# A change to a kernel

A Trainium2 kernel in raw Bass. Each change is traced through the code before it is run; then its result is given, and at the end why.

## The reference

~~~python
import numpy as np
import jax
import jax.numpy as jnp
def _softmax(x, axis=-1):
    return jax.nn.softmax(x, axis=axis)
def _gelu(x):
    return jax.nn.gelu(x, approximate=True)
def _silu(x):
    return jax.nn.silu(x)
def _sigmoid(x):
    return jax.nn.sigmoid(x)
def _layernorm(x, axis=-1, eps=1e-05):
    m = jnp.mean(x, axis=axis, keepdims=True)
    v = jnp.var(x, axis=axis, keepdims=True)
    return (x - m) / jnp.sqrt(v + eps)
def _scatter_add(tgt, idx, src, axis=0):
    return tgt.at[idx].add(src)
def _segment_sum(src, seg, n):
    return jax.ops.segment_sum(src, seg, n)
kernel_name = 'mk_xattn_ffn_d1_seqx_r8_5c8827'
def setup_inputs(seed: int=0):
    np.random.seed(seed)
    _w = jnp.asarray
    def _rec_inputs():
        import jax
        import jax.numpy as jnp
        _rk = jax.random.key(seed)
        x = -0.0003929 + 0.9999 * jax.random.normal(jax.random.fold_in(_rk, 1), (1, 1024, 128), jnp.float32)
        _lenS = 1024 - jax.random.randint(jax.random.fold_in(_rk, 7), (1,), 0, max(1, 1024 // 4) + 1, jnp.int32)
        _lenS2 = 6404 - jax.random.randint(jax.random.fold_in(_rk, 8), (1,), 0, max(1, 6404 // 4) + 1, jnp.int32)
        _ctx_1024P = jax.random.normal(jax.random.fold_in(_rk, 11), (1, 16, 128), jnp.float32)
        _ctx_1024c = jax.random.dirichlet(jax.random.fold_in(_rk, 511), 0.3 * jnp.ones((16,), jnp.float32), (1, 6404))
        _ctx_1024t = jnp.einsum('bsk,bkd->bsd', _ctx_1024c, _ctx_1024P)
        _ctx_1024t = _ctx_1024t * jax.lax.rsqrt(jnp.mean(jnp.square(_ctx_1024t)) + 1e-12) * 0.953939
        ctx_1024 = -1.39393e-06 + 0.999914 * (_ctx_1024t + 0.3 * jax.random.normal(jax.random.fold_in(_rk, 611), (1, 6404, 128), jnp.float32))
        return (x, ctx_1024)
    x, ctx_1024 = _rec_inputs()
    def _L0_xattn_setup():
        import jax, jax.numpy as jnp
        import numpy as np
        B, C_LEN, Q_LEN, D = (8, 256, 64, 128)
        key = jax.random.key(seed)
        ks = jax.random.split(key, 10)
        scale = 1.0 / np.sqrt(D)
        return {'c': jax.random.normal(ks[0], (B, C_LEN, D), dtype=jnp.float32), 'q': jax.random.normal(ks[1], (B, Q_LEN, D), dtype=jnp.float32), 'w_cq': jax.random.normal(ks[2], (D,), dtype=jnp.float32) * scale, 'b_cq': jax.random.normal(ks[3], (), dtype=jnp.float32) * scale, 'w_c': jax.random.normal(ks[4], (D,), dtype=jnp.float32) * scale, 'b_c': jax.random.normal(ks[5], (), dtype=jnp.float32) * scale, 'w_q': jax.random.normal(ks[6], (D,), dtype=jnp.float32) * scale, 'b_q': jax.random.normal(ks[7], (), dtype=jnp.float32) * scale, 'W_l': jax.random.normal(ks[8], (D, 4 * D), dtype=jnp.float32) * (1.0 / np.sqrt(4 * D)), 'b_l': jax.random.normal(ks[9], (D,), dtype=jnp.float32) * (1.0 / np.sqrt(4 * D))}
    _L0_xattn_all = _L0_xattn_setup()
    _L0_xattn_in = {k: v for k, v in _L0_xattn_all.items() if k in ('w_cq', 'b_cq', 'w_c', 'b_c', 'w_q', 'b_q', 'W_l', 'b_l')}
    del _L0_xattn_all
    def _L0_ffn_setup():
        import jax, jax.numpy as jnp
        import numpy as np
        B, S, H, F, E = (4, 256, 128, 512, 8)
        key = jax.random.key(seed)
        ks = jax.random.split(key, 8)
        s = 1.0 / np.sqrt(H)
        sf = 1.0 / np.sqrt(F)
        return {'x': jax.random.normal(ks[0], (B, S, H), jnp.float32), 'wr': jax.random.uniform(ks[1], (H, E), jnp.float32, -s, s), 'br': jax.random.uniform(ks[2], (E,), jnp.float32, -s, s), 'w1': jax.random.uniform(ks[3], (E, H, F), jnp.float32, -s, s), 'b1': jax.random.uniform(ks[4], (E, F), jnp.float32, -s, s), 'w2': jax.random.uniform(ks[5], (E, F, H), jnp.float32, -sf, sf), 'b2': jax.random.uniform(ks[6], (E, H), jnp.float32, -sf, sf)}
    _L0_ffn_all = _L0_ffn_setup()
    _L0_ffn_in = {k: v for k, v in _L0_ffn_all.items() if k in ('wr', 'br', 'w1', 'b1', 'w2', 'b2')}
    del _L0_ffn_all
    return {'x': x, 'ctx_1024': ctx_1024, 'L0_xattn_w_cq': _L0_xattn_in['w_cq'], 'L0_xattn_b_cq': _L0_xattn_in['b_cq'], 'L0_xattn_w_c': _L0_xattn_in['w_c'], 'L0_xattn_b_c': _L0_xattn_in['b_c'], 'L0_xattn_w_q': _L0_xattn_in['w_q'], 'L0_xattn_b_q': _L0_xattn_in['b_q'], 'L0_xattn_W_l': _L0_xattn_in['W_l'], 'L0_xattn_b_l': _L0_xattn_in['b_l'], 'L0_ffn_wr': _L0_ffn_in['wr'], 'L0_ffn_br': _L0_ffn_in['br'], 'L0_ffn_w1': _L0_ffn_in['w1'], 'L0_ffn_b1': _L0_ffn_in['b1'], 'L0_ffn_w2': _L0_ffn_in['w2'], 'L0_ffn_b2': _L0_ffn_in['b2']}
def reference(x, ctx_1024, L0_xattn_w_cq, L0_xattn_b_cq, L0_xattn_w_c, L0_xattn_b_c, L0_xattn_w_q, L0_xattn_b_q, L0_xattn_W_l, L0_xattn_b_l, L0_ffn_wr, L0_ffn_br, L0_ffn_w1, L0_ffn_b1, L0_ffn_w2, L0_ffn_b2):
    import jax
    import jax.numpy as jnp
    def _L0_xattn_ref(c, q, w_cq, b_cq, w_c, b_c, w_q, b_q, W_l, b_l):
        import jax, jax.numpy as jnp
        import numpy as np
        B, C_LEN, Q_LEN, D = (8, 256, 64, 128)
        cq = jnp.einsum('bcd,bqd,d->bcq', c, q, w_cq) + b_cq
        s = (c @ w_c + b_c)[:, :, None] + (q @ w_q + b_q)[:, None, :] + cq
        a = jax.nn.softmax(s, axis=2)
        c2q_att = jnp.einsum('bcq,bqd->bcd', a, q)
        b_att = jax.nn.softmax(jnp.max(s, axis=2), axis=1)
        q2c_att = jnp.einsum('bc,bcd->bd', b_att, c)[:, None, :]
        x = jnp.concatenate([c, c2q_att, c * c2q_att, c * q2c_att], axis=-1)
        z = x @ W_l.T + b_l
        return z
    def _L0_ffn_ref(x, wr, br, w1, b1, w2, b2):
        import jax, jax.numpy as jnp
        import numpy as np
        B, S, H, F, E = (4, 256, 128, 512, 8)
        scores = jnp.einsum('bsh,he->bse', x, wr) + br
        expert_id = jnp.argmax(scores, axis=-1)
        h = jnp.einsum('bsh,ehf->ebsf', x, w1) + b1[:, None, None, :]
        h = jax.nn.gelu(h, approximate=False)
        y = jnp.einsum('ebsf,efh->ebsh', h, w2) + b2[:, None, None, :]
        one_hot = jax.nn.one_hot(expert_id, E, dtype=x.dtype)
        out = jnp.einsum('ebsh,bse->bsh', y, one_hot)
        return out
    x = x + _L0_xattn_ref(_layernorm(x, axis=-1), ctx_1024, L0_xattn_w_cq, L0_xattn_b_cq, L0_xattn_w_c, L0_xattn_b_c, L0_xattn_w_q, L0_xattn_b_q, L0_xattn_W_l, L0_xattn_b_l)
    x = x + _L0_ffn_ref(_layernorm(x, axis=-1), L0_ffn_wr, L0_ffn_br, L0_ffn_w1, L0_ffn_b1, L0_ffn_w2, L0_ffn_b2)
    return x
_drawn_inputs = setup_inputs
def setup_inputs(seed=0):
    import zlib
    import numpy as np
    out = dict(_drawn_inputs(seed))
    spreads = {}
    factors = {'L0_ffn_b1': 3.742}
    for name, (base, spread) in spreads.items():
        noise = np.random.default_rng([zlib.crc32(name.encode()), seed]).standard_normal(out[name].shape)
        drawn = base * np.exp(spread * noise) if base else spread * noise
        out[name] = jnp.asarray(drawn.astype(out[name].dtype))
    for name, factor in factors.items():
        out[name] = (out[name] * factor).astype(out[name].dtype)
    return out
~~~

## The kernel

This version passes the check below. Parts that the changes do not touch are left out, as marked.

~~~python
import concourse.bass as bass
from concourse import mybir
from contextlib import ExitStack
import math
F32 = mybir.dt.float32
F16 = mybir.dt.float16
I32 = mybir.dt.int32
ACT = mybir.ActivationFunctionType
ALU = mybir.AluOpType
AX = mybir.AxisListType
P = 128
def build(nc, x, ctxT, ctx, w_cq, w_c, w_q, b3, wlT, b_l, wr, br, w1, b1, w2, b2, out):
    N, D = x.shape
    Q = ctx.shape[0]
    E, _, F = w1.shape
    T = N // P
    QT = -(-Q // P)
    QF = Q // P
    QTAIL = Q - QF * P
    QP = QT * P
    FC = F // P
    CH = 512
    NCH = -(-Q // CH)
    GR = 2 * CH
    NG = -(-Q // GR)
    TW = GR // P
    TAILP = QP - (NG - 1) * GR
    GS = 16.0
    LIFT = 14 * math.log(2.0)
    EPS = 1e-5
    NB = T + E - 1
    ROUTE_CONSTS = 17
    ROW = 2 * D + 1
    NOWHERE = 1 << 20
    RING = 3
    XRE = E * F + (F + D) + (F + D) // 2
    LAG = 4
    def cols(k, size):
        return k * size, min((k + 1) * size, Q)
    def tiles(e):
        return range(e * TW, min((e + 1) * TW, QT))
    es = ExitStack()
    with es:
        def sb(name, shape, dt=F32):
            return es.enter_context(nc.sbuf_tensor(name, shape, dt))
        def sem(name):
            return es.enter_context(nc.semaphore(name))
# ... lines 48 to 53 left out
        w2p = sb("w2p", [P, 2, E * F], F16)
        qTh = sb("qTh", [P, Q], F16)
        qTl = sb("qTl", [P, Q], F16)
        qn = sb("qn", [P, QT, 2, D], F16)
        S = sb("S", [P, Q])
# ... lines 59 to 61 left out
        PT = sb("PT", [P, 2 * QT, P], F16)
# ... lines 63 to 82 left out
        wl = sb("wl", [P, 4, D])
# ... lines 84 to 100 left out
        before = sb("before", [P, P], F16)
        ones16 = sb("ones16", [P, P], F16)
        iota_e = sb("iota_e", [P, E])
        ints = sb("ints", [P, NB * E], I32)
        kedge = sb("kedge", [P, E, T])
        slot_no = sb("slot_no", [P, NB, E])
        tri = sb("tri", [P, E, E])
        token = sb("token", [P, T], I32)
        ids = sb("ids", [P, RING], I32)
        aT, caT = S[:, 0:N], S[:, N:2 * N]
        pay = S[:, 2 * N:2 * N + T * ROW].rearrange("p (t w) -> p t w", w=ROW)
        at = [0]
        def carve(n, dt=F32):
            at[0] += n
            return S[:, at[0] - n:at[0]].bitcast(dt) if dt != F32 else S[:, at[0] - n:at[0]]
        xblk = carve(RING * D).rearrange("p (r d) -> p r d", d=D)
        rest = carve(NB * (D + 1)).rearrange("p (b w) -> p b w", w=D + 1)
        hf = carve(RING * F).rearrange("p (r f) -> p r f", f=F)
        at[0] = 2 * N + T * ROW
        more = carve(E * T).rearrange("p (a b) -> p a b", b=T)
        rank = carve(T * E).rearrange("p (a b) -> p a b", b=E)
        rsc = carve(T * E).rearrange("p (a b) -> p a b", b=E)
        cand = carve(T * E).rearrange("p (a b) -> p a b", b=E)
        past = carve(NB * E).rearrange("p (a b) -> p a b", b=E)
        oneh = carve(T * E // 2, F16).rearrange("p (a b) -> p a b", b=E)
        nblk, sblk, eblk = carve(E), carve(E), carve(E)
        posf, rmx, bexpf = carve(T), carve(T), carve(NB)
        pos, bexp = carve(T, I32), carve(NB, I32)
        empty = Phl[:, 2, :, :].rearrange("p a w -> p (a w)").bitcast(F32)[:, 0:ROW]
        Pc = Phl[:, :, :, :].rearrange("p r a w -> p (r a w)")
        hp = Pc[:, 0:RING * 2 * F].rearrange("p (r a f) -> p r a f", r=RING, a=2)
        xTp = Pc[:, RING * 2 * F:RING * 2 * F + RING * 2 * P].rearrange("p (r a w) -> p r a w", r=RING, a=2)
        x2n = pay[:, :, 0:D]
        x1 = pay[:, :, D:2 * D]
        x2T = Pf[:, 0, 0:N]
        yf = stageT[:, 0:RING * D].rearrange("p (r d) -> p r d", d=D)
# ... lines 137 to 140 left out
        psS = [es.enter_context(nc.psum_tensor(f"psS{i}", [P, GR], F32)) for i in range(3)]
        psX = es.enter_context(nc.psum_tensor("psX", [P, CH], F32))
        psT = [psS[2][:, 0:CH], psS[2][:, CH:GR], psX]
        psO = es.enter_context(nc.psum_tensor("psO", [P, CH], F32))
# ... lines 145 to 155 left out
        w2_landed = sem("w2_landed")
# ... lines 157 to 169 left out
        scores_in_psum = sem("scores_in_psum")
# ... lines 171 to 173 left out
        exp_done = sem("exp_done")
        pT_landed = [sem(f"pT_landed{e}") for e in range(NG)]
        high_done = sem("high_done")
        low_done = sem("low_done")
# ... lines 178 to 191 left out
        caT_ready = sem("caT_ready")
# ... lines 193 to 222 left out
        y_ready = sem("y_ready")
        y_landed = [sem(f"y_landed{i}") for i in range(RING)]
        xs = nc.dram_tensor("rows_by_expert", [NB * P, ROW], F32).ap()
        block = es.enter_context(nc.Block())
        psH = [psS[i][:, 0:CH] for i in range(RING)]
        psY = [psS[i][:, CH:CH + 2 * D] for i in range(RING)]
        psXT = [psX, psO, psX]
        H = T // 2
        GROUPS = ((0, H), (H, T - 1), (T - 1, T))
        aT_psum = [psS[2][:, 0:CH], psS[2][:, CH:GR], psO[:, 0:P]]
        z_psum = [psS[0][:, 0:CH], psS[1][:, 0:CH], psO[:, P:P + D]]
        x2T_psum = [psS[2][:, 0:CH], psS[2][:, CH:GR]]
        router_psum = psS[0][:, CH:CH + T * E]
        rank_psum, count_psum = psS[0][:, 0:T * E], psS[1][:, 0:E]
        POOL_LOW = (3, 5)
        DVE_LOW = [n for n in range(NG) if n not in POOL_LOW]
        def ctx_rows(n):
            j0, j1 = n * 8, min(n * 8 + 8, QT)
            return stageN[:, j0 * D:j1 * D].rearrange("p (j d) -> p j d", d=D), j0, j1
        LOW_POOL = (3,)
        LOW_DVE = [e for e in range(NG) if e not in LOW_POOL]
        def wait_low(eng, t, e):
            if e in LOW_POOL:
                eng.wait_ge(low_pool_done, t * len(LOW_POOL) + LOW_POOL.index(e) + 1)
            else:
                eng.wait_ge(low_done, t * len(LOW_DVE) + LOW_DVE.index(e) + 1)
        def piece(e):
            n, w = len(tiles(e)), cols(e, GR)[1] - e * GR
            buf = Phl[:, e % 3, :, :] if e < NG - 1 else Ptail[:, :, :]
            return (buf.rearrange("p a w -> p (a w)"), buf[:, 0, 0:w], buf[:, 1, 0:w],
                    PT[:, 2 * e * TW:2 * e * TW + 2 * n, :])
        @block.sync
        def _(sp):
            sp.dma_start(x_sb[:, :, :], x.rearrange("(t p) d -> p t d", p=P)).then_inc(x_landed, 16)
            for n in range(NG):
                a, b = cols(n, GR)
                sp.dma_start(stageT[:, a:b], ctxT[:, a:b]).then_inc(qT_landed[n], 16)
            for n in range(NG):
# ... lines 261 to 264 left out
            sp.dma_start(stageN[0:QTAIL, QF * D:QT * D], ctx[QF * P:Q, :]).then_inc(qtail_landed, 16)
            sp.dma_start(wl[:, :, :], wlT.rearrange("(k p) o -> p k o", p=P)).then_inc(late_landed, 16)
            sp.wait_ge(empty_ready, 2)
            sp.dma_start(xs.rearrange("(k p) w -> p k w", p=P),
                         empty[:, :].unsqueeze(1).broadcast_to([P, NB, ROW])).then_inc(slots_emptied, 16)
            sp.wait_ge(qTl_ready, len(DVE_LOW))
            sp.wait_ge(qTl_pool_ready, len(POOL_LOW))
            sp.dma_start(stageT[:, 0:E * F].rearrange("p (e f) -> p e f", f=F),
                         w1.rearrange("e h f -> h e f")).then_inc(w1_landed, 16)
# ... lines 274 to 277 left out
            def transpose(t, e, has_prev):
                wait_low(sp, t, e)
                if has_prev:
                    sp.wait_ge(pv_done, (t - 1) * NG + e + 1)
                else:
                    sp.wait_ge(qn_ready, e + 1)
                src, _, _, dst = piece(e)
                sp.dma_start_transpose(dst, src).then_inc(pT_landed[e], 16)
            for t in range(T):
                for e in range(NG):
                    transpose(t, e, t > 0)
                if t == T // 2 - 1:
                    sp.wait_ge(w_low, T // 2)
                    sp.dma_start(stageT[:, 0:E * F].rearrange("p (e k d) -> p e k d", k=FC, d=D),
                                 w2.rearrange("e (k p) d -> p e k d", p=P)).then_inc(w2_landed, 16)
            sp.wait_ge(rows_sent, 16 * T)
            for i in range(RING):
                sp.dma_start(xblk[:, i, :], xs[i * P:(i + 1) * P, 0:D]).then_inc(x_blk_landed[i], 16)
            sp.dma_start(rest[:, :, :],
                         xs.rearrange("(b p) w -> p b w", p=P)[:, :, D:ROW]).then_inc(rest_landed, 16)
            with sp.Fori(0, NB // RING - 1) as k:
                for i in range(RING):
# ... lines 300 to 302 left out
        NSMALL = 6
        NLATE = 2
        @block.gpsimd
        def _(pool):
            nc.gpsimd.memset(idf[:, :], 0.0).then_inc(consts_ready, 1)
            nc.gpsimd.memset(ones[:, :], 1.0).then_inc(consts_ready, 1)
            pool.wait_ge(consts_ready, 2)
            nc.gpsimd.affine_select(out=idf[:, :], in_=idf[:, :], compare_op=ALU.not_equal, fill=1.0, base=0,
                                    pattern=[[-1, P]], channel_multiplier=1).then_inc(consts_ready, 1)
            nc.gpsimd.memset(stageN[:, QF * D:QT * D], 0.0).then_inc(tail_zeroed, 1)
            nc.gpsimd.memset(Ptail[:, :, :], 0.0).then_inc(consts_ready, 1)
            nc.gpsimd.memset(empty[:, :], 0.0).then_inc(empty_ready, 1)
            pool.wait_ge(empty_ready, 1)
            nc.gpsimd.iota(empty[:, 2 * D:ROW].bitcast(I32), pattern=[[0, 1]], base=NOWHERE,
                           channel_multiplier=0).then_inc(empty_ready, 1)
            for n in POOL_LOW:
                a, b = cols(n, GR)
                pool.wait_ge(qTh_ready, n + 1)
                nc.gpsimd.tensor_tensor(qTl[:, a:b], stageT[:, a:b], qTh[:, a:b],
                                        ALU.subtract).then_inc(qTl_pool_ready, 1)
            for n in range(NG):
                pool.wait_ge(qnh_ready, n + 1)
                src, j0, j1 = ctx_rows(n)
                nc.gpsimd.tensor_tensor(qn[:, j0:j1, 1, :], src, qn[:, j0:j1, 0, :],
                                        ALU.subtract).then_inc(qn_ready, 1)
            step = [0]
            def then(ins):
                step[0] += 1
                ins.then_inc(route_consts, 1)
                pool.wait_ge(route_consts, step[0])
            def numbers(dst, n, pattern, base=0):
                then(nc.gpsimd.iota(ints[:, 0:n], pattern=pattern, base=base, channel_multiplier=0))
                then(nc.gpsimd.tensor_copy(dst, ints[:, 0:n]))
# ... lines 336 to 344 left out
            then(nc.gpsimd.iota(token[:, :], pattern=[[P, T]], base=0, channel_multiplier=1))
            pool.wait_ge(b12_landed, 64)
            then(nc.gpsimd.memset(b12[:, :], 0.0))
            then(nc.gpsimd.tensor_copy(b12[0:E, :], b12f[0:E, :]))
            then(nc.gpsimd.tensor_copy(b12t[32:32 + E, :], b12f[32:32 + E, :]))
            nc.gpsimd.tensor_tensor(b12[32:32 + E, :], b12f[32:32 + E, :], b12t[32:32 + E, :],
                                    ALU.subtract).then_inc(b12_ready, 1)
            pool.wait_ge(b12_ready, 1)
            then(nc.gpsimd.memset(pick[:, :, :], 0.0))
            for r in (0, 32):
                then(nc.gpsimd.affine_select(out=pick[:, :, :], in_=pick[:, :, :], compare_op=ALU.not_equal, fill=1.0,
                                             base=-r, pattern=[[-1, E], [0, P]], channel_multiplier=1))
            WC = E * F // (T // 2)
            def beside(t, first, parts, landed):
                at = pool.snap((t - first) * WC, min_val=0, max_val=E * F - WC)
                for e in LOW_POOL:
                    pool.wait_ge(high_done, t * NG + e + 1)
                    _, hi, lo, _ = piece(e)
                    nc.gpsimd.tensor_tensor(lo, Pf[:, e % 3, 0:hi.shape[1]], hi,
                                            ALU.subtract).then_inc(low_pool_done, 1)
                src = stageT[:, bass.ds(at, WC)]
                pool.wait_ge(landed, 16)
                nc.gpsimd.tensor_copy(parts[:, 0, bass.ds(at, WC)], src).then_inc(w_high, 1)
                pool.wait_ge(w_high, t + 1)
                nc.gpsimd.tensor_tensor(parts[:, 1, bass.ds(at, WC)], src,
                                        parts[:, 0, bass.ds(at, WC)], ALU.subtract).then_inc(w_low, 1)
            pool.wait_ge(x_re_landed, 16)
            pool.wait_ge(small_landed, 16 * NSMALL)
            nc.gpsimd.tensor_tensor(x_re, x_re, blr[:, :].unsqueeze(1).broadcast_to([P, T, D]),
                                    ALU.add).then_inc(x_re_ready, 1)
            with pool.Fori(0, T // 2) as t:
                beside(t, 0, w1p, w1_landed)
            with pool.Fori(T // 2, T) as t:
                beside(t, T // 2, w2p, w2_landed)
            pool.wait_ge(x2n_ready, T)
            nc.gpsimd.tensor_copy(pay[:, :, 2 * D:ROW].bitcast(I32), token[:, :].unsqueeze(2)).then_inc(tokens_ready, 1)
            pool.wait_ge(tokens_ready, 1)
            pool.wait_ge(slots_emptied, 16)
            pool.wait_ge(pos_ready, 1)
            for t in range(T):
                pool.indirect_dma_start(out=xs, out_offset=bass.IndirectOffsetOnAxis(ap=pos[:, t:t + 1], axis=0),
                                        in_=pay[:, t, :], in_offset=None).then_inc(rows_sent, 16)
            for b in range(NB):
                i = b % RING
                pool.wait_ge(y_ready, b + 1)
                pool.indirect_dma_start(out=out, out_offset=bass.IndirectOffsetOnAxis(ap=ids[:, i:i + 1], axis=0),
                                        in_=yf[:, i, :], in_offset=None, bounds_check=N - 1,
                                        oob_is_err=False).then_inc(y_landed[i], 16)
            for i in range(RING):
                pool.wait_ge(y_landed[i], 16 * (NB // RING))
        @block.scalar
        def _(act):
# ... lines 397 to 401 left out
            act.dma_start(wrs[:, :], wr).then_inc(late_landed, 16)
            def deviation(n, t0, t1):
                act.wait_ge(var_ready, n)
                nc.scalar.activation(sc1[:, t0:t1], sc2[:, t0:t1], ACT.Sqrt).then_inc(sqrt_ready, 1)
            deviation(1, 0, T)
            for n in range(NG):
                a, b = cols(n, GR)
                act.wait_ge(qT_landed[n], 16)
                nc.scalar.copy(qTh[:, a:b], stageT[:, a:b]).then_inc(qTh_ready, 1)
            for n in range(NG):
                act.wait_ge(qn_landed[n], 16)
# ... lines 413 to 416 left out
            def exp_piece(t, e):
                a, b = cols(e, GR)
                if e == 0:
                    act.wait_ge(negb_ready, t + 1)
                if e >= 3:
                    wait_low(act, t, e - 3)
                elif not isinstance(t, int):
                    wait_low(act, t - 1, (NG - 1, 4, 5)[e])
                nc.scalar.activation(Pf[:, e % 3, 0:b - a], S[:, a:b], ACT.Exp, bias=negb[:, bass.ds(t, 1)],
                                     accum_out=Lp[:, bass.ds(t * NG + e, 1)]).then_inc(exp_done, 1)
            def high(t, e, has_prev):
                act.wait_ge(exp_done, t * NG + e + 1)
                if e == NG - 1 and has_prev:
                    act.wait_ge(pT_landed[e], 16 * t)
# ... lines 431 to 440 left out
            def step(t, has_prev):
                for e in range(NG):
                    exp_piece(t, e)
                    high(t, e, has_prev)
# ... lines 445 to 459 left out
            def x_high(b, i):
                act.wait_ge(xT_in_psum, b + 1)
                if not isinstance(b, int) or b >= RING:
                    act.wait_ge(h_in_psum, b - RING + 1)
                nc.scalar.copy(xTp[:, i, 0, :], psXT[i][:, 0:P]).then_inc(xT_high, 1)
            def hidden(b, i):
                act.wait_ge(h_in_psum, b + 1)
                if not isinstance(b, int) or b >= RING:
                    act.wait_ge(h_low, b - RING + 1)
                    act.wait_ge(y_in_psum, b - RING + 1)
                nc.scalar.activation(hf[:, i, :], psH[i], ACT.Gelu).then_inc(gelu_done, 1)
                act.wait_ge(gelu_done, b + 1)
                nc.scalar.copy(hp[:, i, 0, :], hf[:, i, :]).then_inc(h_high, 1)
# ... lines 473 to 482 left out
        def _(dve):
            chain = [0]
            def link(ins):
                chain[0] += 1
                ins.then_inc(dve_chain, 1)
                dve.wait_ge(dve_chain, chain[0])
            norms = [0]
            def statistics(src, t0, t1):
                for t in range(t0, t1):
                    last = nc.vector.bn_stats(out=st[:, t, :], in_=src[:, t, :])
                link(last)
                for t in range(t0, t1):
                    last = nc.vector.bn_aggr(out=mv[:, t, :], in_=st[:, t, :])
                link(last)
            def normalise(src, dst, t0, t1, done):
                r = slice(t0, t1)
                nc.vector.tensor_scalar(sc2[:, r], mv[:, r, 1], EPS, None, ALU.add).then_inc(var_ready, 1)
# ... lines 500 to 523 left out
            def low_qT(n):
                a, b = cols(n, GR)
                dve.wait_ge(qTh_ready, n + 1)
                nc.vector.tensor_tensor(qTl[:, a:b], stageT[:, a:b], qTh[:, a:b],
                                        ALU.subtract).then_inc(qTl_ready, 1)
            def scores(u, n, has_prev):
                a, b = cols(n, GR)
                dve.wait_ge(scores_in_psum, u * NG + n + 1)
                if has_prev:
                    dve.wait_ge(exp_done, (u - 1) * NG + n + 1)
                    if n == 0:
                        dve.wait_ge(negb_ready, u)
                nc.vector.tensor_scalar(out=S[:, a:b], in0=psS[n % 3][:, 0:b - a], scalar1=1.0 / GS, scalar2=None,
                                        op0=ALU.mult, op1=ALU.max,
                                        accum_out=mxp[:, n:n + 1]).then_inc(scores_out, 1)
            def row_max(u):
                dve.wait_ge(scores_out, (u + 1) * NG)
                nc.vector.tensor_reduce(out=mx[:, bass.ds(u, 1)], in_=mxp[:, :], axis=AX.X,
                                        op=ALU.max).then_inc(max_parts, 1)
                dve.wait_ge(max_parts, u + 1)
                nc.vector.tensor_scalar(negb[:, bass.ds(u, 1)], mx[:, bass.ds(u, 1)], -1.0, LIFT,
                                        ALU.mult, ALU.add).then_inc(negb_ready, 1)
            def low(t, e):
                if e in LOW_POOL:
                    return
                dve.wait_ge(high_done, t * NG + e + 1)
                _, hi, lo, _ = piece(e)
                nc.vector.tensor_tensor(lo, Pf[:, e % 3, 0:hi.shape[1]], hi, ALU.subtract).then_inc(low_done, 1)
            def attended(t, odd):
                nc.vector.tensor_reduce(out=Ls[:, :], in_=Lp[:, bass.ds(t * NG, NG)], axis=AX.X,
                                        op=ALU.add).then_inc(o_small, 1)
                dve.wait_ge(o_small, 3 * t + 1)
                nc.vector.reciprocal(Li[:, :], Ls[:, :]).then_inc(o_small, 1)
                dve.wait_ge(o_small, 3 * t + 2)
                dve.wait_ge(pv_done, (t + 1) * NG)
                nc.vector.tensor_scalar(otmp[:, :], psA[odd][:, 0:D], Li[:, :], None, ALU.mult).then_inc(o_small, 1)
                dve.wait_ge(o_small, 3 * t + 3)
                nc.vector.scalar_tensor_tensor(out=a_sb[:, bass.ts(t, D)], in0=psA[odd][:, D:2 * D], scalar=Li[:, :],
                                               in1=otmp[:, :], op0=ALU.mult, op1=ALU.add).then_inc(o_out, 1)
            def step(t, odd, has_prev, has_next):
                for e in range(NG):
                    if e == LAG and has_prev:
                        attended(t - 1, 1 - odd)
                    if has_next:
                        scores(t + 1, e, True)
                    low(t, e)
                if has_next:
                    row_max(t + 1)
# ... lines 572 to 574 left out
                if n >= 1:
                    scores(0, n - 1, False)
            scores(0, NG - 1, False)
            row_max(0)
            step(0, 0, False, True)
            with dve.Fori(1, T - 2, 2) as t:
                step(t, 1, True, True)
                step(t + 1, 0, True, True)
            def transposed(g):
                t0, t1 = GROUPS[g]
                a, b = t0 * P, t1 * P
                dve.wait_ge(aT_in_psum, g + 1)
                dve.wait_ge(exp_done, (T - 1) * NG + 2)
                link(nc.vector.tensor_copy(aT[:, a:b], aT_psum[g][:, 0:b - a]))
                nc.vector.tensor_tensor(caT[:, a:b], aT[:, a:b], cT[:, a:b], ALU.mult).then_inc(caT_ready, 1)
            def residual(g):
                dve.wait_ge(x_re_ready, 1)
                t0, t1 = GROUPS[g]
                dve.wait_ge(z_in_psum, g + 1)
                dve.wait_ge(exp_done, (T - 1) * NG + 5)
                link(nc.vector.tensor_tensor(x1[:, t0:t1, :],
                                             z_psum[g][:, 0:(t1 - t0) * D].rearrange("p (t d) -> p t d", d=D),
                                             x_re[:, t0:t1, :], ALU.add))
            def router_operand(h):
                dve.wait_ge(x2T_in_psum, h + 1)
                nc.vector.tensor_copy(x2T[:, h * H * P:(h + 1) * H * P], x2T_psum[h][:, :]).then_inc(x2T_ready, 1)
            dve.wait_ge(row_term_in_psum, 1)
            link(nc.vector.tensor_tensor(Mrow[:, :], mx[:, :], psS[0][:, 0:T], ALU.add))
            nc.vector.tensor_reduce(out=m1[:, :], in_=Mrow[:, :], axis=AX.X, op=ALU.max).then_inc(m1_ready, 1)
            low(T - 1, 0)
            dve.wait_ge(m1T_in_psum, 1)
            nc.vector.tensor_reduce(out=m2[:, :], in_=psS[1][0:1, 0:P], axis=AX.X, op=ALU.max).then_inc(m2_ready, 1)
            low(T - 1, 1)
            dve.wait_ge(top_in_psum, 1)
            nc.vector.tensor_scalar(nM[:, :], psS[0][:, CH:CH + 1], -1.0, None, ALU.mult).then_inc(nM_ready, 1)
            low(T - 1, 2)
            attended(T - 2, 0)
            transposed(0)
            low(T - 1, 4)
            transposed(1)
            dve.wait_ge(q2c_in_psum, 1)
            link(nc.vector.reciprocal(Bi[:, :], psS[1][:, CH:CH + 1]))
            link(nc.vector.tensor_tensor(q2c[:, :], psS[0][:, CH:CH + 1], Bi[:, :], ALU.mult))
            dve.wait_ge(late_landed, 16 * NLATE)
            nc.vector.scalar_tensor_tensor(out=wc2[:, :], in0=wl[:, 3, :], scalar=q2c[:, :], in1=wl[:, 0, :],
                                           op0=ALU.mult, op1=ALU.add).then_inc(wc2_ready, 1)
            low(T - 1, 5)
            low(T - 1, 6)
            residual(0)
            statistics(x1, 0, H)
            normalise(x1, x2n, 0, H, x2n_ready)
            residual(1)
            statistics(x1, H, T - 1)
            attended(T - 1, 1)
            transposed(2)
            router_operand(0)
            residual(2)
            statistics(x1, T - 1, T)
            normalise(x1, x2n, H, T, x2n_ready)
            router_operand(1)
            dve.wait_ge(router_in_psum, 1)
            link(nc.vector.tensor_tensor(rsc[:, :, :], router_psum.rearrange("p (t e) -> p t e", e=E),
                                         brs[:, :].unsqueeze(1).broadcast_to([P, T, E]), ALU.add))
            link(nc.vector.tensor_reduce(out=rmx[:, :], in_=rsc[:, :, :], axis=AX.X, op=ALU.max))
# ... lines 639 to 665 left out
            def x_low(b, i):
                dve.wait_ge(xT_high, b + 1)
                nc.vector.tensor_tensor(xTp[:, i, 1, :], psXT[i][:, 0:P], xTp[:, i, 0, :],
                                        ALU.subtract).then_inc(xT_low, 1)
            def hidden_low(b, i):
                dve.wait_ge(h_high, b + 1)
                nc.vector.tensor_tensor(hp[:, i, 1, :], hf[:, i, :], hp[:, i, 0, :], ALU.subtract).then_inc(h_low, 1)
            def finish(b, i):
                dve.wait_ge(y_in_psum, b + 1)
                nc.vector.tensor_tensor(yt[:, i, :], psY[i][:, 0:D], rest[:, bass.ds(b, 1), 0:D], ALU.add)\
                    .then_inc(y_part, 1)
                dve.wait_ge(y_part, b + 1)
                nc.vector.tensor_copy(ids[:, i:i + 1], rest[:, bass.ds(b, 1), D:D + 1].bitcast(I32))
                nc.vector.tensor_tensor(yf[:, i, :], psY[i][:, D:2 * D], yt[:, i, :], ALU.add).then_inc(y_ready, 1)
# ... lines 680 to 699 left out
        def _(pe):
            pe.wait_ge(consts_ready, 3)
            for t in range(T):
                pe.wait_ge(c_ready, t + 1)
                last = nc.tensor.transpose(psT[t // 4][:, (t % 4) * P:(t % 4 + 1) * P], c_sb[:, t, :], idf[:, :])
                if t % 4 == 3:
                    last.then_inc(cT_in_psum, 1)
            def scores(u, c, has_prev):
                a, b = cols(c, CH)
# ... lines 709 to 719 left out
                if c % 2 == 1 or c == NCH - 1:
                    last.then_inc(scores_in_psum, 1)
            def weighted(t, odd, e, has_prev):
                pe.wait_ge(pT_landed[e], 16 * (t + 1))
                if not has_prev:
                    pe.wait_ge(qn_ready, e + 1)
                if has_prev and e == 0 and (not isinstance(t, int) or t > 1):
                    pe.wait_ge(o_out, t - 1)
                n = len(tiles(e))
                for i, j in enumerate(tiles(e)):
                    nc.tensor.matmul(psA[odd][:, 0:2 * D], PT[:, 2 * e * TW + i, :],
                                     qn[:, j, :, :].rearrange("p a d -> p (a d)"),
                                     start=(j == 0), stop=False, skip_group_check=True)
                    last = nc.tensor.matmul(psA[odd][:, 0:D], PT[:, 2 * e * TW + n + i, :], qn[:, j, 0, :],
                                            start=False, stop=(j == QT - 1), skip_group_check=True)
                last.then_inc(pv_done, 1)
            def step(t, odd, has_prev, has_next):
                for e in range(NG):
                    if has_next:
                        for c in range(2 * e, min(2 * e + 2, NCH)):
                            scores(t + 1, c, True)
                    if e >= LAG:
                        weighted(t, odd, e - LAG, has_prev)
                    elif has_prev:
                        weighted(t - 1, 1 - odd, NG - LAG + e, True)
            pe.wait_ge(g_ready, 3)
            for c in range(NCH):
                if c % 2 == 0 and c // 2 in DVE_LOW:
                    pe.wait_ge(qTl_ready, DVE_LOW.index(c // 2) + 1)
                elif c % 2 == 0:
                    pe.wait_ge(qTl_pool_ready, POOL_LOW.index(c // 2) + 1)
                scores(0, c, False)
            step(0, 0, False, True)
            pe.wait_ge(qn_ready, NG)
            with pe.Fori(1, T - 2, 2) as t:
                step(t, 1, True, True)
                step(t + 1, 0, True, True)
            def turn_a(g):
                t0, t1 = GROUPS[g]
                pe.wait_ge(o_out, t1)
                for t in range(t0, t1):
                    last = nc.tensor.transpose(aT_psum[g][:, (t - t0) * P:(t - t0 + 1) * P],
                                               a_sb[:, t * D:(t + 1) * D], idf[:, :])
                last.then_inc(aT_in_psum, 1)
            def linear_a(g):
                t0, t1 = GROUPS[g]
                pe.wait_ge(caT_ready, g + 1)
                if g < 2:
                    pe.wait_ge(nM_ready, 1)
                pe.wait_ge(late_landed, 16 * NLATE)
                for t in range(t0, t1):
                    dst = z_psum[g][:, (t - t0) * D:(t - t0 + 1) * D]
                    r = slice(t * P, (t + 1) * P)
                    nc.tensor.matmul(dst, aT[:, r], wl[:, 1, :], start=(t == t0), stop=False, skip_group_check=True)
                    nc.tensor.matmul(dst, caT[:, r], wl[:, 2, :], start=False, stop=False, skip_group_check=True)
            def linear_c(g):
                t0, t1 = GROUPS[g]
                pe.wait_ge(wc2_ready, 1)
                for t in range(t0, t1):
                    last = nc.tensor.matmul(z_psum[g][:, (t - t0) * D:(t - t0 + 1) * D], cT[:, t * P:(t + 1) * P],
                                            wc2[:, :], start=False, stop=(t == t1 - 1), skip_group_check=True)
                last.then_inc(z_in_psum, 1)
            def turn_x2(h):
                pe.wait_ge(x2n_ready, (h + 1) * H)
                for t in range(h * H, (h + 1) * H):
                    last = nc.tensor.transpose(x2T_psum[h][:, (t - h * H) * P:(t - h * H + 1) * P], x2n[:, t, :],
                                               idf[:, :])
                last.then_inc(x2T_in_psum, 1)
            def router(h):
                pe.wait_ge(x2T_ready, h + 1)
                for t in range(h * H, (h + 1) * H):
                    last = nc.tensor.matmul(router_psum[:, t * E:(t + 1) * E], x2T[:, t * P:(t + 1) * P], wrs[:, :],
                                            start=True, stop=True)
                if h == 1:
                    last.then_inc(router_in_psum, 1)
            pe.wait_ge(scores_out, T * NG)
            nc.tensor.matmul(psS[0][:, 0:T], ones[0:3, :], b3r[:, :], start=True, stop=False, skip_group_check=True)
            for t in range(T):
                last = nc.tensor.matmul(psS[0][:, t:t + 1], cT[:, t * P:(t + 1) * P], vecs[:, 2:3],
                                        start=False, stop=(t == T - 1), skip_group_check=True)
            last.then_inc(row_term_in_psum, 1)
            for e in (3, 4):
                weighted(T - 2, 0, e, True)
            pe.wait_ge(m1_ready, 1)
            nc.tensor.transpose(psS[1][0:1, 0:P], m1[:, :], idf[:, :]).then_inc(m1T_in_psum, 1)
            weighted(T - 2, 0, 5, True)
            pe.wait_ge(m2_ready, 1)
            nc.tensor.matmul(psS[0][:, CH:CH + 1], ones[0:1, :], m2[:, :], start=True, stop=True)\
                .then_inc(top_in_psum, 1)
            weighted(T - 2, 0, 6, True)
            turn_a(0)
            turn_a(1)
            weighted(T - 1, 1, 0, True)
            weighted(T - 1, 1, 1, True)
            linear_a(0)
            pe.wait_ge(eb_ready, 1)
            for t in range(T):
                nc.tensor.matmul(psS[0][:, CH:CH + 1], c_sb[:, t, :], eb[:, t:t + 1], start=(t == 0), stop=(t == T - 1))
            nc.tensor.matmul(psS[1][:, CH:CH + 1], ones[:, :], es1[:, :], start=True, stop=True)\
                .then_inc(q2c_in_psum, 1)
            weighted(T - 1, 1, 2, True)
            linear_c(0)
            weighted(T - 1, 1, 3, True)
            linear_a(1)
            linear_c(1)
            for e in (4, 5, 6):
                weighted(T - 1, 1, e, True)
            turn_x2(0)
            turn_a(2)
            linear_a(2)
            linear_c(2)
            router(0)
            turn_x2(1)
            router(1)
            pe.wait_ge(chosen_ready, 1)
            nc.tensor.matmul(rank_psum, before[:, :], oneh[:, :, :].rearrange("p t e -> p (t e)"),
                             start=True, stop=False, skip_group_check=True)
            for t in range(T - 1):
                nc.tensor.matmul(rank_psum[:, (t + 1) * E:T * E], ones16[:, :],
                                 oneh[:, t, :].unsqueeze(1).broadcast_to([P, T - 1 - t, E]),
                                 start=False, stop=(t == T - 2), skip_group_check=True)
            for t in range(T):
                last = nc.tensor.matmul(count_psum, ones16[:, :], oneh[:, t, :], start=(t == 0), stop=(t == T - 1))
            last.then_inc(ranks_in_psum, 1)
            def turn(lap, i):
                pe.wait_ge(x_blk_landed[i], 16 * (lap + 1))
                b = lap * RING + i
                ago = (1, 3, 2)[i]
                if not isinstance(b, int) or b >= ago:
                    pe.wait_ge(xT_low, b - ago + 1)
                nc.tensor.transpose(psXT[i][:, 0:P], xblk[:, i, :], idf[:, :]).then_inc(xT_in_psum, 1)
            expert_reg = [pe.alloc_register(f"expert{j}") for j in range(RING + 2)]
            def experts(b, n):
                pe.reg_load(expert_reg[0:n], bexp[0:1, bass.ds(b, n)])
                return [pe.snap(r, min_val=0, max_val=E - 1) for r in expert_reg[0:n]]
            def up(b, i, e, fresh):
# ... lines 856 to 859 left out
                for f in range(FC):
# ... lines 861 to 865 left out
                    last = nc.tensor.matmul(dst, b12[:, f * P:(f + 1) * P],
                                            pick[:, bass.ds(e, 1), :].rearrange("p o w -> p (o w)"),
                                            start=False, stop=True)
                last.then_inc(h_in_psum, 1)
            def down(b, i, e, fresh):
                pe.wait_ge(h_low, b + 1)
# ... lines 872 to 880 left out
                nc.tensor.matmul(psY[i][:, 0:D], pick[:, bass.ds(e, 1), :].rearrange("p o w -> p (o w)"),
                                 b12[:, F:F + D], start=False, stop=True, skip_group_check=True).then_inc(y_in_psum, 1)
            pe.wait_ge(b12_ready, 1)
            pe.wait_ge(route_consts, ROUTE_CONSTS)
# ... lines 885 to 905 left out
def kernel(**inputs):
# ... lines 907 to 930 left out
    args = [nc.dram_tensor(k, v.shape, _mybir.dt.from_np(v.dtype), kind="ExternalInput").ap()
            for k, v in arrays.items()]
    args.append(nc.dram_tensor("out_x", arrays["in_x"].shape, _mybir.dt.float32, kind="ExternalOutput").ap())
# ... lines 934 to 937 left out
~~~

## The check

Each version is built for the chip and then run in the instruction-level simulator with its race detector on. The run must end, and the outputs must be finite and agree with the reference within bounds. A version can fail by a data race, a semaphore race, a deadlock, NaN or inf, wrong values, a read of memory that it has not written, or a refusal by the build. The simulator fills memory that was never written with NaN and refuses most reads of bytes that still belong to an earlier tile. The race detector takes semaphore waits and drains, with what follows from them, as order. Queue order serves between TensorE's matmuls and transposes, except in the row-tile case below; on another engine it does not order a compute instruction's write after an earlier compute instruction's read, whatever the distance. It also counts as data races, when nothing orders them, two engines on one PSUM bank and 32-partition quadrant, reads included; two matmuls from different row tiles of one tiling mode into one bank and quadrant; and two Pool instructions in which different Q7 cores both read or both write the same 16 partitions, the cores being counted from each operand's start partition. A wait on an engine's compute instruction covers its earlier compute instructions. Most reads of SBUF or PSUM bytes last written under another tensor's name are refused, padding included.

## Change 1, to the kernel above

~~~diff
--- before.py
+++ after.py
@@ -107,8 +107,8 @@
         tri = sb("tri", [P, E, E])
         token = sb("token", [P, T], I32)
         ids = sb("ids", [P, RING], I32)
-        aT, caT = S[:, 0:N], S[:, N:2 * N]
-        pay = S[:, 2 * N:2 * N + T * ROW].rearrange("p (t w) -> p t w", w=ROW)
+        aT, caT = qTh[:, 0:2 * N].bitcast(F32), qTh[:, 2 * N:4 * N].bitcast(F32)
+        pay = qTl[:, 0:2 * T * ROW].bitcast(F32).rearrange("p (t w) -> p t w", w=ROW)
         at = [0]
         def carve(n, dt=F32):
             at[0] += n
@@ -116,7 +116,6 @@
         xblk = carve(RING * D).rearrange("p (r d) -> p r d", d=D)
         rest = carve(NB * (D + 1)).rearrange("p (b w) -> p b w", w=D + 1)
         hf = carve(RING * F).rearrange("p (r f) -> p r f", f=F)
-        at[0] = 2 * N + T * ROW
         more = carve(E * T).rearrange("p (a b) -> p a b", b=T)
         rank = carve(T * E).rearrange("p (a b) -> p a b", b=E)
         rsc = carve(T * E).rearrange("p (a b) -> p a b", b=E)
@@ -229,7 +228,8 @@
         psXT = [psX, psO, psX]
         H = T // 2
         GROUPS = ((0, H), (H, T - 1), (T - 1, T))
-        aT_psum = [psS[2][:, 0:CH], psS[2][:, CH:GR], psO[:, 0:P]]
+        TURNS = ((0, H), (H, T - 2), (T - 2, T - 1), (T - 1, T))
+        aT_psum = [psS[2][:, 0:CH], psS[2][:, CH:GR], psS[2][:, CH:GR], psO[:, 0:P]]
         z_psum = [psS[0][:, 0:CH], psS[1][:, 0:CH], psO[:, P:P + D]]
         x2T_psum = [psS[2][:, 0:CH], psS[2][:, CH:GR]]
         router_psum = psS[0][:, CH:CH + T * E]
@@ -242,7 +242,9 @@
         LOW_POOL = (3,)
         LOW_DVE = [e for e in range(NG) if e not in LOW_POOL]
         def wait_low(eng, t, e):
-            if e in LOW_POOL:
+            if isinstance(t, int) and t == T - 1:
+                eng.wait_ge(low_done, t * len(LOW_DVE) + e + 1)
+            elif e in LOW_POOL:
                 eng.wait_ge(low_pool_done, t * len(LOW_POOL) + LOW_POOL.index(e) + 1)
             else:
                 eng.wait_ge(low_done, t * len(LOW_DVE) + LOW_DVE.index(e) + 1)
@@ -355,9 +357,11 @@
                 then(nc.gpsimd.affine_select(out=pick[:, :, :], in_=pick[:, :, :], compare_op=ALU.not_equal, fill=1.0,
                                              base=-r, pattern=[[-1, E], [0, P]], channel_multiplier=1))
             WC = E * F // (T // 2)
-            def beside(t, first, parts, landed):
-                at = pool.snap((t - first) * WC, min_val=0, max_val=E * F - WC)
-                for e in LOW_POOL:
+            def beside(t, first, parts, landed, last=False):
+                at = (t - first) * WC
+                if not last:
+                    at = pool.snap(at, min_val=0, max_val=E * F - WC)
+                for e in LOW_POOL if not last else ():
                     pool.wait_ge(high_done, t * NG + e + 1)
                     _, hi, lo, _ = piece(e)
                     nc.gpsimd.tensor_tensor(lo, Pf[:, e % 3, 0:hi.shape[1]], hi,
@@ -374,8 +378,9 @@
                                     ALU.add).then_inc(x_re_ready, 1)
             with pool.Fori(0, T // 2) as t:
                 beside(t, 0, w1p, w1_landed)
-            with pool.Fori(T // 2, T) as t:
+            with pool.Fori(T // 2, T - 1) as t:
                 beside(t, T // 2, w2p, w2_landed)
+            beside(T - 1, T // 2, w2p, w2_landed, last=True)
             pool.wait_ge(x2n_ready, T)
             nc.gpsimd.tensor_copy(pay[:, :, 2 * D:ROW].bitcast(I32), token[:, :].unsqueeze(2)).then_inc(tokens_ready, 1)
             pool.wait_ge(tokens_ready, 1)
@@ -544,7 +549,7 @@
                 nc.vector.tensor_scalar(negb[:, bass.ds(u, 1)], mx[:, bass.ds(u, 1)], -1.0, LIFT,
                                         ALU.mult, ALU.add).then_inc(negb_ready, 1)
             def low(t, e):
-                if e in LOW_POOL:
+                if e in LOW_POOL and not (isinstance(t, int) and t == T - 1):
                     return
                 dve.wait_ge(high_done, t * NG + e + 1)
                 _, hi, lo, _ = piece(e)
@@ -581,17 +586,17 @@
                 step(t, 1, True, True)
                 step(t + 1, 0, True, True)
             def transposed(g):
-                t0, t1 = GROUPS[g]
+                t0, t1 = TURNS[g]
                 a, b = t0 * P, t1 * P
+                dve.wait_ge(scores_in_psum, T * NG)
                 dve.wait_ge(aT_in_psum, g + 1)
-                dve.wait_ge(exp_done, (T - 1) * NG + 2)
                 link(nc.vector.tensor_copy(aT[:, a:b], aT_psum[g][:, 0:b - a]))
                 nc.vector.tensor_tensor(caT[:, a:b], aT[:, a:b], cT[:, a:b], ALU.mult).then_inc(caT_ready, 1)
             def residual(g):
                 dve.wait_ge(x_re_ready, 1)
                 t0, t1 = GROUPS[g]
                 dve.wait_ge(z_in_psum, g + 1)
-                dve.wait_ge(exp_done, (T - 1) * NG + 5)
+                dve.wait_ge(scores_in_psum, T * NG)
                 link(nc.vector.tensor_tensor(x1[:, t0:t1, :],
                                              z_psum[g][:, 0:(t1 - t0) * D].rearrange("p (t d) -> p t d", d=D),
                                              x_re[:, t0:t1, :], ALU.add))
@@ -604,14 +609,15 @@
             low(T - 1, 0)
             dve.wait_ge(m1T_in_psum, 1)
             nc.vector.tensor_reduce(out=m2[:, :], in_=psS[1][0:1, 0:P], axis=AX.X, op=ALU.max).then_inc(m2_ready, 1)
+            transposed(0)
             low(T - 1, 1)
             dve.wait_ge(top_in_psum, 1)
             nc.vector.tensor_scalar(nM[:, :], psS[0][:, CH:CH + 1], -1.0, None, ALU.mult).then_inc(nM_ready, 1)
+            transposed(1)
             low(T - 1, 2)
+            low(T - 1, 3)
             attended(T - 2, 0)
-            transposed(0)
             low(T - 1, 4)
-            transposed(1)
             dve.wait_ge(q2c_in_psum, 1)
             link(nc.vector.reciprocal(Bi[:, :], psS[1][:, CH:CH + 1]))
             link(nc.vector.tensor_tensor(q2c[:, :], psS[0][:, CH:CH + 1], Bi[:, :], ALU.mult))
@@ -619,6 +625,7 @@
             nc.vector.scalar_tensor_tensor(out=wc2[:, :], in0=wl[:, 3, :], scalar=q2c[:, :], in1=wl[:, 0, :],
                                            op0=ALU.mult, op1=ALU.add).then_inc(wc2_ready, 1)
             low(T - 1, 5)
+            transposed(2)
             low(T - 1, 6)
             residual(0)
             statistics(x1, 0, H)
@@ -626,7 +633,7 @@
             residual(1)
             statistics(x1, H, T - 1)
             attended(T - 1, 1)
-            transposed(2)
+            transposed(3)
             router_operand(0)
             residual(2)
             statistics(x1, T - 1, T)
@@ -755,22 +762,26 @@
                 step(t, 1, True, True)
                 step(t + 1, 0, True, True)
             def turn_a(g):
-                t0, t1 = GROUPS[g]
+                t0, t1 = TURNS[g]
                 pe.wait_ge(o_out, t1)
+                if g == 2:
+                    pe.wait_ge(caT_ready, 2)
                 for t in range(t0, t1):
                     last = nc.tensor.transpose(aT_psum[g][:, (t - t0) * P:(t - t0 + 1) * P],
                                                a_sb[:, t * D:(t + 1) * D], idf[:, :])
                 last.then_inc(aT_in_psum, 1)
             def linear_a(g):
-                t0, t1 = GROUPS[g]
+                t0, t1 = TURNS[g]
                 pe.wait_ge(caT_ready, g + 1)
                 if g < 2:
                     pe.wait_ge(nM_ready, 1)
                 pe.wait_ge(late_landed, 16 * NLATE)
                 for t in range(t0, t1):
-                    dst = z_psum[g][:, (t - t0) * D:(t - t0 + 1) * D]
+                    k = t // H if t < T - 1 else 2
+                    dst = z_psum[k][:, (t - GROUPS[k][0]) * D:(t - GROUPS[k][0] + 1) * D]
                     r = slice(t * P, (t + 1) * P)
-                    nc.tensor.matmul(dst, aT[:, r], wl[:, 1, :], start=(t == t0), stop=False, skip_group_check=True)
+                    nc.tensor.matmul(dst, aT[:, r], wl[:, 1, :], start=(t == GROUPS[k][0]), stop=False,
+                                     skip_group_check=True)
                     nc.tensor.matmul(dst, caT[:, r], wl[:, 2, :], start=False, stop=False, skip_group_check=True)
             def linear_c(g):
                 t0, t1 = GROUPS[g]
@@ -798,35 +809,37 @@
                 last = nc.tensor.matmul(psS[0][:, t:t + 1], cT[:, t * P:(t + 1) * P], vecs[:, 2:3],
                                         start=False, stop=(t == T - 1), skip_group_check=True)
             last.then_inc(row_term_in_psum, 1)
-            for e in (3, 4):
-                weighted(T - 2, 0, e, True)
+            turn_a(0)
+            turn_a(1)
             pe.wait_ge(m1_ready, 1)
             nc.tensor.transpose(psS[1][0:1, 0:P], m1[:, :], idf[:, :]).then_inc(m1T_in_psum, 1)
-            weighted(T - 2, 0, 5, True)
+            weighted(T - 2, 0, 3, True)
             pe.wait_ge(m2_ready, 1)
             nc.tensor.matmul(psS[0][:, CH:CH + 1], ones[0:1, :], m2[:, :], start=True, stop=True)\
                 .then_inc(top_in_psum, 1)
+            weighted(T - 2, 0, 4, True)
+            linear_a(0)
+            weighted(T - 2, 0, 5, True)
+            linear_a(1)
             weighted(T - 2, 0, 6, True)
-            turn_a(0)
-            turn_a(1)
-            weighted(T - 1, 1, 0, True)
-            weighted(T - 1, 1, 1, True)
-            linear_a(0)
             pe.wait_ge(eb_ready, 1)
             for t in range(T):
                 nc.tensor.matmul(psS[0][:, CH:CH + 1], c_sb[:, t, :], eb[:, t:t + 1], start=(t == 0), stop=(t == T - 1))
             nc.tensor.matmul(psS[1][:, CH:CH + 1], ones[:, :], es1[:, :], start=True, stop=True)\
                 .then_inc(q2c_in_psum, 1)
+            weighted(T - 1, 1, 0, True)
+            weighted(T - 1, 1, 1, True)
+            turn_a(2)
+            linear_c(0)
             weighted(T - 1, 1, 2, True)
-            linear_c(0)
             weighted(T - 1, 1, 3, True)
-            linear_a(1)
+            linear_a(2)
             linear_c(1)
             for e in (4, 5, 6):
                 weighted(T - 1, 1, e, True)
             turn_x2(0)
-            turn_a(2)
-            linear_a(2)
+            turn_a(3)
+            linear_a(3)
             linear_c(2)
             router(0)
             turn_x2(1)
~~~

### Trace

1. Hunks, in order.
- `aT, caT` move from `S` to `qTh`, and `pay` moves from `S` to `qTl`, as F32 views.
- The `at[0]` reset goes, so the small `carve` tiles now start right after `hf`.
- `TURNS` has four groups. `aT_psum` gets a fourth entry, with entries 1 and 2 both on `psS[2][:, CH:GR]`.
- `wait_low` uses `low_done` for an integer t == T-1.
- Pool's last `beside` is peeled out and drops its piece 3; DVE `low(T-1,3)` takes it.
- `transposed` and `residual` wait on `scores_in_psum` instead of `exp_done`.
- DVE's tail is reordered, as are `turn_a`, `linear_a` and the PE tail.

2. Sizes. N=1024, Q=6404, T=8, NG=7, ROW=257, NB=15. `qTh[:, 0:2048]` and `qTh[:, 2048:4096]` give 1024 F32 each. `qTl[:, 0:4112]` gives 2056 = 8*257 F32. Both end below 6404, and a row is 12808 bytes, divisible by 4. The carves are 384 + 1935 + 1536 = 3855, then four of 64, then 120, 32, 24, 8, 8, 15, 8, 15, ending at 4341 of 6404. Every start is a whole F32 word, so the F16 and I32 views are element aligned. The tensor names stay the same for writer and reader, so no bytes change name.

3. Can DVE write `aT` or `x1` while the scores still read `qTh` or `qTl`? PE's last `scores(7,12)` raises `scores_in_psum` to 56, and both functions wait for `T * NG` = 56. PE's earlier instructions are covered by that wait. DVE's own reads of `qTh` in `low_qT` precede `qTl_ready`, which PE waited for up to 5. Pool's precede `qTl_pool_ready`, waited for up to 2. Those reads are therefore behind the same wait. Part of PE `scores` is left out, but its operands can only be read before its increment.

4. Do the moved small tiles in `S` collide with the exponentials? `more` starts at 3855, inside piece 3, and the rest reaches piece 4. `rsc` is written after DVE's `low(T-1, 6)`, which waits `high_done` >= 56; ACT's `high` waits `exp_done` first. All reads of `S` are over by then. `xblk` and `rest` are loaded after `rows_sent`, later still. `hf` needs `h_in_psum`, which follows routing. The new layout has no live overlap among them, because `pay` has left `S`.

5. `low_done` counts. Tiles 0..6 give 6*7 = 42. The last tile adds seven in order 0,1,2,3,4,5,6, as the DVE tail is written. The new wait is 42+e+1: 43 at e=0, 46 at e=3, 49 at e=6. SP calls `transpose` with Python integers, so it takes this branch and no longer needs `low_pool_done` 8. Pool gives only 7 now.

6. ACT also calls `wait_low` through `exp_piece`. With an integer 7, `exp_piece(7,6)` waits `low_done` 46, which is reachable. With a loop value instead, it would wait `low_pool_done` >= 8, which never comes. The lines that drive tile 7 on ACT are left out. Nothing printed shows a loop value reaching 7, so this remains an exposure rather than a finding.

7. Pool's peeled call: `at` = 3*1024 = 3072, and `bass.ds(3072, 1024)` ends at 4096 = E*F. `w_high` waits 8 after seven loop trips plus this one. `w2_landed` is already 16. The loop from 4 to 6 uses offsets 0, 1024, 2048. The dropped `high_done` wait guarded only piece 3.

8. DVE `low(7,3)` reads `Pf[:,0]` and writes the low half of `Phl` slot 0 after `high_done` 53. `exp_piece(7,6)` reuses `Pf[:,0]` and is held by the wait of step 6. Part of `high` is left out, including its guard on slot reuse; the diff does not touch it. The later DVE write of `x2T` over `Pf[:,0]` follows `attended(7)`, whose `pv_done` 56 rests on transposes that waited for `low_done`. The same-engine read before write is thus ordered by semaphores.

9. Turns. `turn_a(0)` and `(1)` want `o_out` 4 and 6. Step 6 on DVE ran `attended(5)`, and `scores_out` 56 comes after it, so both are met and all of `psS` is drained. `turn_a(2)` rewrites the bank `turn_a(1)` used: it waits `caT_ready` 2, which follows the linked copy out of that bank. It also needs `o_out` 7 from `attended(6)`. `aT_in_psum` runs 1, 2, 3, 4 and `transposed(g)` waits g+1. `turn_x2(1)` comes back to this bank only after `x2n_ready` 8, beyond `transposed(2)`.

10. `linear_a`: g=0 has t 0..3, k=0, start at 0. g=1 has t 4,5, k=1, start at 4. g=2 has t 6, k=1, columns 256:384, start false. Does tile 6 accumulate on old data? By the Trainium skill's PSUM page, the start at t=4 clears the bits of the whole bank and a later write without it overwrites where they are clear. Nothing writes columns 256:384 in between: `psS[1][:, CH:CH+1]` is another bank. `linear_c(1)` then adds after `linear_a(2)`. g=3 has t 7, k=2, start true.

11. Bank conflicts. `linear_a(0)` writes the bank of the row term, and `linear_a(1)` that of `m1`'s transpose. `nM_ready` follows DVE's `m1` and `m2` work, both linked or waited on through PE. The top value in `psS[0][:, CH]` is read before `nM_ready`, and `eb_ready` guards its rewriting as before. `turn_a(1)` beside `transposed(0)` touches two different banks of `psS[2]`.

12. Deadlock walk.
- PE posts both turns before waiting on `m1_ready`; DVE then finds `aT_in_psum` 1 in `transposed(0)`.
- `top_in_psum` is issued before `linear_a(0)`, which needs `nM_ready`. DVE reaches that after `low(7,1)`.
- `linear_a(1)` needs `transposed(1)`, which comes directly next.
- `attended(6)` needs `pv_done` 49, and PE posts it before `eb_ready`.
- Even if `eb` comes last on ACT, `exp_piece(7,6)` needs only `low(7,3)`, placed before DVE's wait on `q2c_in_psum`. Transposes (7,e) need `pv_done` 43..49, already posted.
- `turn_a(2)` is before `linear_c(0)`, and both needs precede DVE's `transposed(2)`.
- `linear_a(2)` wants `caT_ready` 3, after `low(7,5)`. That low needs `high(7,5)`, and no later PE work.
- `low(7,6)` follows and feeds `weighted(7,1,6)`. `turn_a(3)` waits `o_out` 8, and `linear_a(3)` waits `caT_ready` 4 from `transposed(3)`.
No cycle appears.

13. Weighing. The riskiest new access is DVE writing over `qTh` and `qTl`; `dve.wait_ge(scores_in_psum, T * NG)` closes it. The shared turn bank is closed by `pe.wait_ge(caT_ready, 2)`. The one open exposure is the unseen form of ACT's last tile, which would hang the run if it used a loop value. No printed line shows a fault, so the forecast is a pass.

Verdict before the run: it passes the check (chance of passing: 80 in 100).

### Result

The version passed the check.

## Why change 1 passed

A near version gave wrong values:

~~~text
output 0 (1, 1024, 128): relative error 4.755e+05 (under 2e-2 is asked for); farthest at (0, 972, 84): 12775952.0 for 0.5954013466835022
~~~

From that version to this one (the hunks that bear on the fault; 6 others are left out):

~~~diff
--- before.py
+++ after.py
@@ -833,5 +839,5 @@
                 weighted(T - 1, 1, e, True)
             turn_x2(0)
-            turn_a(2)
+            turn_a(3)
             linear_a(3)
             linear_c(2)
~~~

The change splits the turning of the attention output into four groups, so each `turn_a(g)` on PE must pair by number with `transposed(g)` on DVE. The semaphore cannot tell them apart: `aT_in_psum` only counts, and any call adds 1. What keeps it right is the call `turn_a(3)` after `turn_x2(0)`: it waits `o_out` 8 and transposes tile 7 into `psO[:, 0:P]`, which `transposed(3)` copies.

The near version had `turn_a(2)` there. It waited for `o_out` 7 instead of 8, turned tile 6 again into `psS[2][:, CH:GR]`, and still raised `aT_in_psum` to 4. `transposed(3)` then copied columns of `psO` that no turn had filled, and `linear_a(3)` multiplied them. The message fits: row 972 lies in tile 7, rows 896 to 1023. The old contents were likely unnormalised attention sums left there by `weighted`, which would explain a finite 12775952.0; the line defining `psA` is not printed, so which tile they belong to is open. Every wait was met and the accesses stayed ordered, so the only symptom was wrong values. The deciding rule comes from the code: count plus destination must match.

The other new reuse, turns 1 and 2 in one bank, is held by `pe.wait_ge(caT_ready, 2)`. The overlay on `qTh` and `qTl` is held by `dve.wait_ge(scores_in_psum, T * NG)`.

On a chip. No chip run of this version is shown, and a pass in the simulator leaves that open.

The trace in hindsight. The forecast was right. Steps 3, 5 and 9 decided it: 56 for `scores_in_psum`, 43 to 49 for the last `low_done`, and `caT_ready` 2 before the shared bank is rewritten. Step 9 matched only the counts 1 to 4; it did not set the bank written by `turn_a(3)`, `psO[:, 0:P]`, against the one read by `transposed(3)`, which is where the near version broke. Steps 6 and 8 rested on left-out ACT lines. The pass settles the doubt of step 6: a loop value of 7 would have waited for `low_pool_done` 8, while Pool gives only 7, so the run would have hung.

To carry over. When a change regroups work handed over by a counting semaphore, match for each count the producer's group index, source tile and destination bank with what the consumer reads. A matching count alone does not show that the right data was produced.
